# A change to a kernel

A Trainium2 kernel in raw Bass for eight cores. Each change is traced through the code before it is run; then its result is given, and at the end why.

## The inputs

From the reference program:

~~~python
kernel_name = 'mk_dlrm_tower_d1_rec_r8_9e8cac'
~~~

The reference program's inputs, by name, type and shape, before any split over the cores:

~~~text
dense_ctx: float32 [2048, 16]
ids: int32 [2048, 40]
tbl_0: float32 [12500, 32]
tbl_1: float32 [125000, 32]
tbl_2: float32 [12500, 32]
tbl_3: float32 [1250, 32]
tbl_4: float32 [125000, 32]
tbl_5: float32 [1250, 32]
tbl_6: float32 [1000, 32]
tbl_7: float32 [1250, 32]
tbl_8: float32 [1000, 32]
tbl_9: float32 [1250, 32]
tbl_10: float32 [1000, 32]
tbl_11: float32 [1000, 32]
tbl_12: float32 [1000, 32]
tbl_13: float32 [125000, 32]
tbl_14: float32 [125000, 32]
tbl_15: float32 [1000, 32]
tbl_16: float32 [12500, 32]
tbl_17: float32 [12500, 32]
tbl_18: float32 [1250, 32]
tbl_19: float32 [1000, 32]
tbl_20: float32 [12500, 32]
tbl_21: float32 [1000, 32]
tbl_22: float32 [1000, 32]
tbl_23: float32 [1000, 32]
tbl_24: float32 [125000, 32]
tbl_25: float32 [1000, 32]
tbl_26: float32 [12500, 32]
tbl_27: float32 [12500, 32]
tbl_28: float32 [125000, 32]
tbl_29: float32 [12500, 32]
tbl_30: float32 [12500, 32]
tbl_31: float32 [1000, 32]
tbl_32: float32 [1250, 32]
tbl_33: float32 [1000, 32]
tbl_34: float32 [12500, 32]
tbl_35: float32 [12500, 32]
tbl_36: float32 [1000, 32]
tbl_37: float32 [1000, 32]
tbl_38: float32 [12500, 32]
tbl_39: float32 [1000, 32]
W_top1: float32 [32, 512]
b_top1: float32 [512]
W_top2: float32 [512, 256]
b_top2: float32 [256]
W_top3: float32 [256, 1]
L0_rec_W: float32 [780, 32, 32]
L0_rec_dense_w: float32 [780, 16]
L0_rec_dense_b: float32 [16]
L0_rec_gamma: float32 [16]
L0_rec_beta: float32 [16]
~~~

## The kernel

This version passes the check below.

~~~python
from contextlib import ExitStack
import concourse.bass as bass
from concourse import mybir
F32 = mybir.dt.float32
F32R = mybir.dt.float32r
I32 = mybir.dt.int32
U16 = mybir.dt.uint16
ALU = mybir.AluOpType
ACT = mybir.ActivationFunctionType
CORES = 8
P = 128
BATCH = 2048
NB = BATCH // CORES
BT = NB // P
FIELDS = 40
E = 32
D = 16
LN_EPS = 0.001
HID1, HID2 = 512, 256
M1, M2 = HID1 // P, HID2 // P
CF = P // E
CHUNKS = FIELDS // CF
ALONE_WITH = {0: None, 2: None, 4: 2, 6: None, 8: 6}
BATCHES = [((0, 0),)]
for _J in range(1, CHUNKS):
    _slots = [(I, _J) for I in range(_J + 1)]
    if _J % 2 == 0:
        _slots.pop()
        if ALONE_WITH[_J] is not None:
            _slots += [(ALONE_WITH[_J], ALONE_WITH[_J]), (_J, _J)]
    BATCHES += [tuple(_slots[n:n + 2]) for n in range(0, len(_slots), 2)]
OPS = [[(r, I, J) for r in rs for I, J in slots if CF * I + r < CF * J + CF - 1] for slots in BATCHES for rs in ((0, 1), (2, 3))]
NO, N_BATCH = len(OPS), len(BATCHES)
FIRST_BATCH = [min(b for b in range(N_BATCH) if BATCHES[b][-1][1] == J) for J in range(CHUNKS)]
UNIT0 = [sum(len(us) for us in OPS[:o]) for o in range(NO)]
NU = sum(len(us) for us in OPS)
W_BLOCK0 = [J * (J + 1) // 2 for J in range(CHUNKS + 1)]
T_RING, PROD_RING, RED_LAG = 3, 6, 2
def tile_of(o, n):
    return (n + len(OPS[o - 1]) * (o % 2)) % CF
TILE_UNITS = [[UNIT0[o] + n for o in range(NO) for n in range(len(OPS[o])) if tile_of(o, n) == tile]
              for tile in range(CF)]
HOT_FIELDS = [6, 8, 10, 11, 12, 15, 19, 21, 22, 23, 25, 31, 33, 36, 37, 39, 3, 5, 7, 9]
GATHER_FIELDS = [f for f in range(FIELDS) if f not in HOT_FIELDS]
HOT_CHUNKS = (0, 1, 2, 4, 6)
GATHER_CHUNKS = (3, 5, 7, 8, 9)
HOT_K = {0: 8, 1: 8, 2: 8, 4: 8, 6: 10}
ONES = [(J, k) for J in HOT_CHUNKS for k in range(HOT_K[J])]
ONES_RING = 14
DVE_BEFORE = {
    (0, 0): 0, (0, 1): 0, (0, 2): 0, (0, 3): 0, (0, 4): 0, (0, 5): 0,
    (1, 0): 0, (1, 1): 0, (1, 2): 0, (1, 3): 0, (1, 4): 0, (1, 5): 0, (1, 6): 0,
    (2, 0): 2, (2, 1): 2, (2, 2): 2, (2, 3): 2, (2, 4): 2, (2, 5): 2,
    (4, 0): 4, (4, 2): 6, (4, 4): 7,
    (6, 0): 15, (6, 4): 17, (6, 8): 19,
}
ACT_ONES = [q for q, block in enumerate(ONES) if block not in DVE_BEFORE]
ROW_BLOCKS = max(HOT_K.values())
_FIELDS_OF = {J: (HOT_FIELDS[CF * HOT_CHUNKS.index(J):] if J in HOT_CHUNKS else GATHER_FIELDS[CF * GATHER_CHUNKS.index(J):])[:CF]
              for J in range(CHUNKS)}
ORDER = [f for J in range(CHUNKS) for f in _FIELDS_OF[J]]
TBL0 = {J: sum(CF * HOT_K[i] for i in HOT_CHUNKS if i < J) for J in HOT_CHUNKS}
TBL_BLOCKS = sum(CF * HOT_K[i] for i in HOT_CHUNKS)
W_CHUNKS = [0, 3, 5, 7, 8, CHUNKS]
W_PARTS = [(W_BLOCK0[a], W_BLOCK0[b]) for a, b in zip(W_CHUNKS, W_CHUNKS[1:])]
DW_CHUNKS = [0, 4, 6, 8, CHUNKS]
DW_PARTS = [(UNIT0[2 * FIRST_BATCH[a]], UNIT0[2 * FIRST_BATCH[b]] if b < CHUNKS else NU)
            for a, b in zip(DW_CHUNKS, DW_CHUNKS[1:])]
LOADS = [
    ('ids', 0), ('table', 0), ('ids', 1), ('w', 0), ('table', 1), ('ids', 2), ('table', 2), ('dw', 0), ('ident', 0),
    ('ids', 4), ('w', 1), ('gathered', 3), ('table', 4), ('ids', 6), ('dw', 1), ('w', 2),
    ('gathered', 5), ('table', 6), ('dw', 2), ('w', 3), ('gathered', 7), ('w', 4), ('dw', 3), ('const', 0),
]
ACT_COPIES = {2: 0, 4: 1}
ACT_LAST_COPIES = tuple(range(7, CHUNKS))
ACT_COLS = tuple(ACT_COPIES.values()) + ACT_LAST_COPIES
DVE_COLS = tuple(J for J in range(CHUNKS) if J not in ACT_COLS)
FIRST_SHARED = 13
SHARED = [2 * b + 1 for b in range(FIRST_SHARED, N_BATCH) if OPS[2 * b + 1][-1][0] == CF - 1]
GATHERS_LEFT = 8
COPY_RING = 3
PIECES = {b: [] for b in range(-1, N_BATCH)}
PIECES[-1] = [('pick', ONES.index((0, k))) for k in range(HOT_K[0])]
for _J in range(1, CHUNKS):
    _first, _count = FIRST_BATCH[_J - 1], FIRST_BATCH[_J] - FIRST_BATCH[_J - 1]
    if _J in GATHER_CHUNKS:
        PIECES[FIRST_BATCH[_J] - 1].append(('rows', _J))
    else:
        for _k in range(HOT_K[_J]):
            PIECES[_first + _k * _count // HOT_K[_J]].append(('pick', ONES.index((_J, _k))))
WARM_START, WARM_STATS, WARM_NORM = 22, 4, 3
def dlrm_tower(nc, dram, y_out):
    with ExitStack() as stack:
        def sb(name, shape, dt=F32):
            return stack.enter_context(nc.sbuf_tensor(name, shape, dt))
        def psum(name, shape):
            return stack.enter_context(nc.psum_tensor(name, shape, F32))
        def sem(name):
            return stack.enter_context(nc.semaphore(name))
        t_ps = psum("t_ps", [P, T_RING, 2, 2, NB])
        h_ps = psum("h_ps", [P, 512])
        plain_ps = psum("plain_ps", [P, 2, NB])
        w = sb("w", [P, W_BLOCK0[CHUNKS], P])
        dw = sb("dw", [P, NU * D])
        n_idx = len(GATHER_FIELDS) * BT
        idx = sb("idx", [P, n_idx + 2 * ROW_BLOCKS], I32)
        row_no = idx[:, n_idx:].bitcast(F32).rearrange("p (s k) -> p s k", s=2)
        x_rows = sb("x_rows", [P, len(GATHER_CHUNKS), BT, P])
        hot_ids = sb("hot_ids", [P, len(HOT_CHUNKS), CF * NB], U16)
        hot_tbl = sb("hot_tbl", [P, TBL_BLOCKS, E])
        hot_ones = sb("hot_ones", [P, ONES_RING, CF, NB])
        t_copy = sb("t_copy", [P, COPY_RING, 2, NB])
        one = sb("one", [P, 1])
        x_cols = sb("x_cols", [P, CHUNKS, NB])
        prod = sb("prod", [P, PROD_RING, CF, NB])
        ident = sb("ident", [P, P])
        warm = sb("warm", [P, NB], F32R)
        h_sb = sb("h_sb", [P, NB])
        sel_sb = sb("sel_sb", [P, D])
        sel_t = sb("sel_t", [D, P])
        centre = sb("centre", [D, P])
        sel_c = sb("sel_c", [P, P])
        stats = sb("stats", [P, BT, 6])
        mv = sb("mv", [P, BT, 2])
        eps = sb("eps", [P, 1])
        std = sb("std", [P, BT])
        inv = sb("inv", [P, BT])
        no_use, no_use2 = sb("no_use", [P, 1]), sb("no_use2", [P, 1])
        gamma_sb = sb("gamma_sb", [P, 1])
        cat_t = sb("cat_t", [P, NB])
        y_sb = sb("y_sb", [1, NB])
        b1_sb = sb("b1_sb", [P, M1])
        spare = hot_ones[:].rearrange("p q c b -> p (q c b)")
        a1 = spare[:, 0:M1 * NB].rearrange("p (m b) -> p m b", m=M1)
        a2 = spare[:, M1 * NB:(M1 + M2) * NB].rearrange("p (m b) -> p m b", m=M2)
        scaled, normed = [spare[:, (M1 + M2 + n) * NB:(M1 + M2 + n + 1) * NB] for n in (0, 1)]
        w2_sb = spare[:, 2048:2048 + M1 * HID2].rearrange("p (m h) -> p m h", m=M1)
        w1_sb = spare[:, 3072:3072 + P]
        b2_sb = sb("b2_sb", [P, M2])
        w3_sb = sb("w3_sb", [P, M2])
        s_ids = sem("s_ids")
        s_ident_in = sem("s_ident_in")
        s_dw = [sem(f"s_dw{n}") for n in range(len(DW_PARTS))]
        s_const = sem("s_const")
        s_hot_ids = {J: sem(f"s_hot_ids{J}") for J in HOT_CHUNKS}
        s_hot_tbl = {J: sem(f"s_hot_tbl{J}") for J in HOT_CHUNKS}
        s_ones_dve = sem("s_ones_dve")
        s_ones_act = sem("s_ones_act")
        s_far = sem("s_far")
        s_one = sem("s_one")
        s_sent = sem("s_sent")
        s_picked = sem("s_picked")
        s_w = [sem(f"s_w{n}") for n in range(len(W_PARTS))]
        s_x = {J: sem(f"s_x{J}") for J in GATHER_CHUNKS}
        s_warm = sem("s_warm")
        s_plain = sem("s_plain")
        s_cols_act = sem("s_cols_act")
        s_cols_dve = sem("s_cols_dve")
        s_t = sem("s_t")
        s_prod = sem("s_prod")
        s_t_copy = sem("s_t_copy")
        s_prod_pool = sem("s_prod_pool")
        s_red = sem("s_red")
        s_ones = sem("s_ones")
        s_h = sem("s_h")
        s_z = sem("s_z")
        s_eps = sem("s_eps")
        s_stats = sem("s_stats")
        s_var = sem("s_var")
        s_inv = sem("s_inv")
        s_centre = sem("s_centre")
        s_sel_c = sem("s_sel_c")
        s_centred = sem("s_centred")
        s_scaled = sem("s_scaled")
        s_inv_cols = sem("s_inv_cols")
        s_normed = sem("s_normed")
        s_std = sem("s_std")
        s_h1 = sem("s_h1")
        s_a1_act = sem("s_a1_act")
        s_a1_dve = sem("s_a1_dve")
        s_h2 = sem("s_h2")
        s_a2_act = sem("s_a2_act")
        s_a2_dve = sem("s_a2_dve")
        s_yps = sem("s_yps")
        s_y = sem("s_y")
        s_out = sem("s_out")
        CONSTS = [(sel_sb[:], "sel"), (sel_t[:], "sel_t"), (centre[:], "centre"), (gamma_sb[:], "gamma"),
                  (cat_t[:], "ctx_in"), (w1_sb, "w1"), (b1_sb[:], "b1"), (w2_sb, "w2"),
                  (b2_sb[:], "b2"), (w3_sb[:], "w3")]
        N_CONST = len(CONSTS)
        GATHERED = 16 * BT * CF
        def slots_of(o):
            n = len(OPS[o])
            if len(BATCHES[o // 2]) == 1:
                return t_ps[:, o % T_RING, 0:n, 0, :]
            return t_ps[:, o % T_RING].rearrange("p n s b -> p (n s) b")[:, 0:n, :]
        def shared_units(o):
            return sum(r == CF - 1 for r, _, _ in OPS[o]) if o in SHARED else 0
        t_banks = t_ps[:].rearrange("p o n s b -> p (o n) (s b)")
        z_ps = plain_ps[:, 0, 0:BT * D].rearrange("p (t d) -> p t d", d=D)
        sel_c_ps = plain_ps[:, 1, 0:P]
        centred_ps = t_banks[:, 0, 0:NB]
        inv_ps = t_banks[:, 1, 0:NB]
        h1_ps = [t_banks[:, 2 + m, 0:NB] for m in range(M1)]
        h2_ps = [[t_banks[:, 0, 0:P], t_banks[:, 1, 0:P]], [h_ps[:, 0:P], plain_ps[:, 0, 0:P]]]
        y_ps = [t_banks[0:1, 2, 0:P], t_banks[0:1, 3, 0:P]]
        def wait_cols(engine, n):
            if n - 1 in ACT_COLS:
                engine.wait_ge(s_cols_act, ACT_COLS.index(n - 1) + 1)
            else:
                engine.wait_ge(s_cols_dve, DVE_COLS.index(n - 1) + 1)
        block = stack.enter_context(nc.Block())
        def load(step, n):
            if step == 'ids':
                h = HOT_CHUNKS.index(n)
                nc.sync.dma_start(hot_ids[:, h, :], dram["hot_ids"][h]).then_inc(s_hot_ids[n], 16)
            elif step == 'gathered':
                nc.sync.wait_ge(s_x[n], GATHERED)
            elif step == 'ident':
                nc.sync.dma_start(ident[:, :], dram["ident"]).then_inc(s_ident_in, 16)
            elif step == 'table':
                b0, b1 = TBL0[n], TBL0[n] + CF * HOT_K[n]
                nc.sync.dma_start(hot_tbl[:, b0:b1, :].rearrange("p b e -> p (b e)"),
                                  dram["hot_tables"][:, b0 * E:b1 * E]).then_inc(s_hot_tbl[n], 16)
            elif step == 'w':
                g0, g1 = W_PARTS[n]
                nc.sync.dma_start(w[:, g0:g1, :].rearrange("p g c -> p (g c)"), dram["w"][:, g0 * P:g1 * P]).then_inc(s_w[n], 16)
            else:
                cols = slice(DW_PARTS[n][0] * D, DW_PARTS[n][1] * D)
                nc.sync.dma_start(dw[:, cols], dram["dw"][:, cols]).then_inc(s_dw[n], 16)
        @block.sync
        def _(sp):
            for step, n in LOADS:
                if step != 'const':
                    load(step, n)
                    continue
                sp.wait_ge(s_picked, len(ONES))
                for dst, src in CONSTS:
                    sp.dma_start(dst, dram[src]).then_inc(s_const, 16)
            sp.wait_ge(s_y, BT)
            sp.dma_start(y_out, y_sb[:, :]).then_inc(s_out, 16)
            sp.wait_ge(s_out, 16)
        @block.gpsimd
        def _(pool):
            def gather(at):
                n, t, c = at // (BT * CF), at // CF % BT, at % CF
                J = GATHER_CHUNKS[n]
                if at:
                    pool.wait_ge(s_sent, at)
                pool.indirect_dma_start(
                    x_rows[:, n, t, E * c:E * c + E], None, dram[f"tbl_{ORDER[CF * J + c]}"],
                    bass.IndirectOffsetOnAxis(ap=idx[:, at:at + 1], axis=0), engine_sem=s_sent,
                ).then_inc(s_x[J], 16)
            pool.wait_ge(s_ids, 16)
            for at in range(n_idx - GATHERS_LEFT):
                gather(at)
            for made, o in enumerate(SHARED):
                if made < GATHERS_LEFT:
                    gather(n_idx - GATHERS_LEFT + made)
                n, own, J = shared_units(o), len(OPS[o]) - shared_units(o), OPS[o][-1][2]
                if made == 0 or OPS[SHARED[made - 1]][-1][2] != J:
                    wait_cols(pool, J + 1)
                pool.wait_ge(s_t_copy, made + 1)
                pool.wait_ge(s_red, o + 1 - PROD_RING)
                xj = x_cols[:, J, :].rearrange("p (u b) -> p u b", u=1).to_broadcast([P, n, NB])
                nc.gpsimd.tensor_tensor(prod[:, o % PROD_RING, own:own + n, :], t_copy[:, made % COPY_RING, 0:n, :], xj,
                                        ALU.mult).then_inc(s_prod_pool, 1)
        @block.scalar
        def _(act):
            def copy_y(t):
                act.wait_ge(s_yps, t + 1)
                nc.scalar.activation(y_sb[:, t * P:t * P + P], y_ps[t], ACT.Copy).then_inc(s_y, 1)
            nc.scalar.dma_start(idx[:, :], dram["ids_in"]).then_inc(s_ids, 16)
            act.wait_ge(s_one, 1)
            nc.scalar.activation(no_use[:, :], one[:, :], ACT.Abs)
            act.wait_ge(s_ids, 16)
            for made, q in enumerate(ACT_ONES):
                J, k = ONES[q]
                if made in ACT_COPIES:
                    chunk = ACT_COPIES[made]
                    act.wait_ge(s_picked, ONES.index((chunk, HOT_K[chunk] - 1)) + 1)
                    nc.scalar.activation(x_cols[:, chunk, :], plain_ps[:, 0, :], ACT.Copy).then_inc(s_cols_act, 1)
                if made == 0 or ONES[ACT_ONES[made - 1]][0] != J:
                    act.wait_ge(s_hot_ids[J], 16)
                if q >= ONES_RING:
                    act.wait_ge(s_picked, q + 1 - ONES_RING)
                block = hot_ones[:, q % ONES_RING].rearrange("p c b -> p (c b)")
                nc.scalar.activation(block, hot_ids[:, HOT_CHUNKS.index(J), :], ACT.Abs,
                                     bias=row_no[:, 1, k:k + 1]).then_inc(s_far, 1)
                act.wait_ge(s_far, made + 1)
                nc.scalar.activation(block, block, ACT.Relu, bias=one[:, 0:1], scale=-1.0).then_inc(s_ones_act, 1)
            for J in range(BATCHES[FIRST_SHARED][-1][1], CHUNKS):
                for b in range(FIRST_BATCH[J], FIRST_BATCH[J + 1] if J + 1 < CHUNKS else N_BATCH):
                    if b == FIRST_BATCH[J] and J in ACT_LAST_COPIES:
                        act.wait_ge(s_plain, GATHER_CHUNKS.index(J) + 1)
                        nc.scalar.activation(x_cols[:, J, :], plain_ps[:, 0, :], ACT.Copy).then_inc(s_cols_act, 1)
                    o = 2 * b + 1
                    if o in SHARED:
                        n, copied = shared_units(o), SHARED.index(o)
                        act.wait_ge(s_t, o + 1)
                        if copied >= COPY_RING:
                            act.wait_ge(s_prod_pool, copied + 1 - COPY_RING)
                        nc.scalar.activation(t_copy[:, copied % COPY_RING, 0:n, :], t_ps[:, o % T_RING, 1, 0:n, :],
                                             ACT.Copy).then_inc(s_t_copy, 1)
                    if b == FIRST_BATCH[CHUNKS - 1] - 1:
                        act.wait_ge(s_eps, 1)
                        nc.scalar.activation(no_use2[:, :], eps[:, :], ACT.Sqrt)
            act.wait_ge(s_const, 16 * N_CONST)
            act.wait_ge(s_centre, 1)
            nc.scalar.activation(sel_c[:, :], sel_c_ps, ACT.Copy).then_inc(s_sel_c, 1)
            act.wait_ge(s_red, NO)
            nc.scalar.activation(h_sb[:, :], h_ps[:, 0:NB], ACT.Copy).then_inc(s_h, 1)
            act.wait_ge(s_var, 1)
            nc.scalar.activation(std[:, :], mv[:, :, 1], ACT.Sqrt, bias=eps[:, :]).then_inc(s_std, 1)
            for m in range(0, M1, 2):
                act.wait_ge(s_h1, m + 1)
                nc.scalar.activation(a1[:, m, :], h1_ps[m], ACT.Relu, bias=b1_sb[:, m:m + 1]).then_inc(s_a1_act, 1)
            for t in range(BT):
                act.wait_ge(s_h2, M2 * t + 1)
                nc.scalar.activation(a2[:, 0, t * P:t * P + P], h2_ps[t][0], ACT.Relu,
                                     bias=b2_sb[:, 0:1]).then_inc(s_a2_act, 1)
                if t:
                    copy_y(t - 1)
            copy_y(BT - 1)
        @block.vector
        def _(dve):
            nc.vector.memset(one[:, :], 1.0).then_inc(s_one, 1)
            nc.vector.memset(warm[:, :].bitcast(F32), 1.0).then_inc(s_warm, 1)
            nc.vector.memset(h_ps[:, 0:NB], 1.0).then_inc(s_ones, 1)
            nc.vector.memset(eps[:, :], LN_EPS).then_inc(s_eps, 1)
            def ones(q):
                J, k = ONES[q]
                if k == 0:
                    dve.wait_ge(s_hot_ids[J], 16)
                if q >= ONES_RING:
                    dve.wait_ge(s_picked, q + 1 - ONES_RING)
                nc.vector.tensor_scalar(hot_ones[:, q % ONES_RING].rearrange("p c b -> p (c b)"),
                                        hot_ids[:, HOT_CHUNKS.index(J), :], row_no[:, 0, k:k + 1], None,
                                        ALU.is_equal).then_inc(s_ones_dve, 1)
            dve.wait_ge(s_ids, 16)
            for o, units in enumerate(OPS):
                n, J = len(units) - shared_units(o), units[-1][2]
                for block, before in DVE_BEFORE.items():
                    if before == o:
                        ones(ONES.index(block))
                if o == 2 * FIRST_BATCH[J]:
                    if J in DVE_COLS:
                        if J in GATHER_CHUNKS:
                            dve.wait_ge(s_plain, GATHER_CHUNKS.index(J) + 1)
                        else:
                            dve.wait_ge(s_picked, ONES.index((J, HOT_K[J] - 1)) + 1)
                        nc.vector.tensor_copy(x_cols[:, J, :], plain_ps[:, 0, :]).then_inc(s_cols_dve, 1)
                    wait_cols(dve, J + 1)
                dve.wait_ge(s_t, o + 1)
                if o >= PROD_RING:
                    dve.wait_ge(s_red, o + 1 - PROD_RING)
                if units[0][2] == J:
                    xj = x_cols[:, J, :].rearrange("p (u b) -> p u b", u=1).to_broadcast([P, n, NB])
                    nc.vector.tensor_tensor(prod[:, o % PROD_RING, 0:n, :], slots_of(o)[:, 0:n, :], xj, ALU.mult).then_inc(s_prod, 1)
                    continue
                other = units[0][2]
                for u in range(0, n, 2):
                    last = nc.vector.tensor_tensor(prod[:, o % PROD_RING, u:u + 2, :], slots_of(o)[:, u:u + 2, :],
                                                   x_cols[:, other:J + 1:J - other, :], ALU.mult)
                last.then_inc(s_prod, 1)
            dve.wait_ge(s_z, 1)
            for t in range(BT):
                last = nc.vector.bn_stats(stats[:, t, :], z_ps[:, t, :])
            last.then_inc(s_stats, 1)
            dve.wait_ge(s_stats, 1)
            for t in range(BT):
                last = nc.vector.bn_aggr(mv[:, t, :], stats[:, t, :])
            last.then_inc(s_var, 1)
            dve.wait_ge(s_const, 16 * N_CONST)
            dve.wait_ge(s_centred, 1)
            nc.vector.tensor_scalar(scaled, centred_ps, gamma_sb[:, 0:1], None, ALU.mult).then_inc(s_scaled, 1)
            dve.wait_ge(s_std, 1)
            nc.vector.reciprocal(inv[:, :], std[:, :]).then_inc(s_inv, 1)
            dve.wait_ge(s_scaled, 1)
            dve.wait_ge(s_inv_cols, 1)
            nc.vector.tensor_tensor(normed, inv_ps, scaled, ALU.mult).then_inc(s_normed, 1)
            for m in range(1, M1, 2):
                dve.wait_ge(s_h1, m + 1)
                nc.vector.tensor_scalar(a1[:, m, :], h1_ps[m], b1_sb[:, m:m + 1], 0.0, ALU.add, ALU.max).then_inc(s_a1_dve, 1)
            for t in range(BT):
                dve.wait_ge(s_h2, M2 * t + 2)
                nc.vector.tensor_scalar(a2[:, 1, t * P:t * P + P], h2_ps[t][1], b2_sb[:, 1:2], 0.0, ALU.add,
                                        ALU.max).then_inc(s_a2_dve, 1)
        @block.tensor
        def _(pe):
            def keep_up(n, spare):
                for _ in range(n):
                    nc.tensor.matmul(spare, warm[:, 0:P], warm[:, :], start=True, stop=True)
            def pick(q):
                J, k = ONES[q]
                if k == 0:
                    pe.wait_ge(s_hot_tbl[J], 16)
                    if J:
                        wait_cols(pe, J)
                if (J, k) in DVE_BEFORE:
                    pe.wait_ge(s_ones_dve, sum(block in DVE_BEFORE for block in ONES[:q + 1]))
                else:
                    pe.wait_ge(s_ones_act, ACT_ONES.index(q) + 1)
                for c in range(CF):
                    last = nc.tensor.matmul(plain_ps[E * c:E * c + E, 0, :], hot_tbl[:, TBL0[J] + c * HOT_K[J] + k, :],
                                            hot_ones[:, q % ONES_RING, c, :], start=(k == 0), stop=(k == HOT_K[J] - 1),
                                            tile_position=(0, E * c))
                last.then_inc(s_picked, 1)
            def rows(J):
                if J == GATHER_CHUNKS[0]:
                    pe.wait_ge(s_ident_in, 16)
                wait_cols(pe, J)
                pe.wait_ge(s_x[J], GATHERED)
                for t in range(BT):
                    last = nc.tensor.transpose(plain_ps[:, 0, t * P:t * P + P], x_rows[:, GATHER_CHUNKS.index(J), t, :],
                                               ident[:, :])
                last.then_inc(s_plain, 1)
            def interact(b):
                slots = BATCHES[b]
                J, newest = slots[-1][1], max(I for I, _ in slots)
                pair = (2 * b, 2 * b + 1)
                for n, (first, _) in enumerate(W_PARTS):
                    if b == FIRST_BATCH[J] and W_BLOCK0[J] == first:
                        pe.wait_ge(s_w[n], 16)
                wait_cols(pe, newest + 1)
                for slot, of in enumerate(slots):
                    for o in pair:
                        if slot == 0 and o >= T_RING:
                            pe.wait_ge(s_prod, o + 1 - T_RING)
                            if o - T_RING in SHARED:
                                pe.wait_ge(s_t_copy, SHARED.index(o - T_RING) + 1)
                        for r in [r for r, I, J_of in OPS[o] if (I, J_of) == of]:
                            rows = slice(E * r, E * r + E)
                            last = nc.tensor.matmul(t_ps[:, o % T_RING, r % 2, slot, :], w[rows, W_BLOCK0[of[1]] + of[0], :],
                                                    x_cols[rows, of[0], :], start=True, stop=True, tile_position=(E * r, 0))
                        if slot == len(slots) - 1:
                            last.then_inc(s_t, 1)
            def reduce(o):
                pe.wait_ge(s_prod, o + 1)
                if o == 0:
                    pe.wait_ge(s_ones, 1)
                for part, (first, _) in enumerate(DW_PARTS):
                    if UNIT0[o] == first:
                        pe.wait_ge(s_dw[part], 16)
                for n in range(len(OPS[o])):
                    if o in SHARED and n == len(OPS[o]) - shared_units(o):
                        pe.wait_ge(s_prod_pool, SHARED.index(o) + 1)
                    u, tile = UNIT0[o] + n, tile_of(o, n)
                    last = nc.tensor.matmul(h_ps[E * tile:E * tile + D, 0:NB], dw[:, u * D:u * D + D],
                                            prod[:, o % PROD_RING, n, :], start=(u == TILE_UNITS[tile][0]),
                                            stop=(u == TILE_UNITS[tile][-1]), tile_position=(0, E * tile))
                last.then_inc(s_red, 1)
            def pieces(b):
                for piece, n in PIECES[b]:
                    if piece == 'pick':
                        pick(n)
                    else:
                        rows(n)
            pe.wait_ge(s_warm, 1)
            keep_up(WARM_START, plain_ps[:, 1, :])
            for b in range(N_BATCH):
                if b == 0:
                    pieces(-1)
                interact(b)
                if b >= RED_LAG:
                    reduce(2 * (b - RED_LAG))
                    reduce(2 * (b - RED_LAG) + 1)
                pieces(b)
            pe.wait_ge(s_const, 16 * N_CONST)
            wait_cols(pe, CHUNKS)
            nc.tensor.matmul(sel_c_ps, sel_t[:, :], centre[:, :], start=True, stop=True).then_inc(s_centre, 1)
            for o in range(2 * (N_BATCH - RED_LAG), NO):
                reduce(o)
            def output(t):
                for m in range(M2):
                    pe.wait_ge(s_a2_dve if m else s_a2_act, t + 1)
                    last = nc.tensor.matmul(y_ps[t], w3_sb[:, m:m + 1], a2[:, m, t * P:t * P + P],
                                            start=(m == 0), stop=(m == M2 - 1))
                last.then_inc(s_yps, 1)
            def first_layer(m, values, start):
                rows = slice(2 * D * m, 2 * D * m + 2 * D)
                return nc.tensor.matmul(h1_ps[m], w1_sb[rows, :], values[rows, :], start=start, stop=not start,
                                        tile_position=(2 * D * m, 0))
            for m in range(M1):
                first_layer(m, cat_t, True)
            pe.wait_ge(s_sel_c, 1)
            pe.wait_ge(s_h, 1)
            for t in range(BT):
                last = nc.tensor.matmul(z_ps[:, t, :], h_sb[:, t * P:t * P + P], sel_sb[:, :], start=True, stop=True)
            last.then_inc(s_z, 1)
            nc.tensor.matmul(centred_ps, sel_c[:, :], h_sb[:, :], start=True, stop=True).then_inc(s_centred, 1)
            keep_up(WARM_STATS, h_ps[:, NB:2 * NB])
            pe.wait_ge(s_inv, 1)
            for t in range(BT):
                last = nc.tensor.matmul(inv_ps[:, t * P:t * P + P], inv[:, t:t + 1].to_broadcast([P, P]), ident[:, :],
                                        start=True, stop=True)
            last.then_inc(s_inv_cols, 1)
            keep_up(WARM_NORM, h_ps[:, NB:2 * NB])
            pe.wait_ge(s_normed, 1)
            for m in range(M1):
                first_layer(m, normed, False).then_inc(s_h1, 1)
            for t in range(BT):
                rows = slice(t * P, t * P + P)
                for q in range(M1):
                    if t == 0:
                        pe.wait_ge(s_a1_dve if q % 2 else s_a1_act, q // 2 + 1)
                    for m in range(M2):
                        last = nc.tensor.matmul(h2_ps[t][m], w2_sb[:, q, m * P:m * P + P], a1[:, q, rows],
                                                start=(q == 0), stop=(q == M1 - 1))
                        if q == M1 - 1:
                            last.then_inc(s_h2, 1)
                if t:
                    output(t - 1)
            output(BT - 1)
def kernel(**inputs):
    import numpy as np
    from concourse.bass_utils import run_bass_kernel_spmd
    nc = bass.Bass("TRN2", target_bir_lowering=False)
    x = {n: np.ascontiguousarray(a) for n, a in inputs.items()}
    assert all(x[f"tbl_{f}"].shape[0] <= P * HOT_K[J] for J in HOT_CHUNKS for f in _FIELDS_OF[J])
    ids = x["ids"][:, ORDER].reshape(CORES, BT, P, CHUNKS, CF)
    low = np.ascontiguousarray(ids).view(np.uint16)[..., 0::2]
    low = low.reshape(CORES, BT, P, CHUNKS, CF)
    hot_ids = low[:, :, :, list(HOT_CHUNKS)].transpose(0, 3, 4, 1, 2).reshape(CORES, len(HOT_CHUNKS), 1, CF * NB)
    hot_ids = np.repeat(hot_ids, P, axis=2)
    ids = ids[:, :, :, list(GATHER_CHUNKS)].transpose(0, 2, 3, 1, 4).reshape(CORES, P, len(GATHER_FIELDS) * BT)
    beta = np.broadcast_to(x["L0_rec_beta"].reshape(D, 1), (CORES, D, NB))
    ctx = np.tile(np.concatenate([beta, x["dense_ctx"].reshape(CORES, NB, D).transpose(0, 2, 1)], axis=1), (1, M1, 1))
    pair = {}
    for i in range(FIELDS):
        for j in range(i + 1, FIELDS):
            pair[i, j] = len(pair)
    w = np.zeros((CF, E, W_BLOCK0[CHUNKS], CF, E), np.float32)
    dw_units = np.zeros((CF, NU, D), np.float32)
    for o, units in enumerate(OPS):
        for n, (r, I, J) in enumerate(units):
            for c in range(CF):
                if CF * I + r < CF * J + c:
                    a, b = ORDER[CF * I + r], ORDER[CF * J + c]
                    p = pair[min(a, b), max(a, b)]
                    w[r, :, W_BLOCK0[J] + I, c] = x["L0_rec_W"][p] if a < b else x["L0_rec_W"][p].T
                    dw_units[c, UNIT0[o] + n] = x["L0_rec_dense_w"][p]
    dw = np.repeat(dw_units.reshape(CF, NU * D), E, axis=0)
    hot_tables = np.zeros((TBL_BLOCKS, P, E), np.float32)
    for J in HOT_CHUNKS:
        for c, f in enumerate(_FIELDS_OF[J]):
            rows = np.zeros((HOT_K[J] * P, E), np.float32)
            rows[:x[f"tbl_{f}"].shape[0]] = x[f"tbl_{f}"]
            b0 = TBL0[J] + c * HOT_K[J]
            hot_tables[b0:b0 + HOT_K[J]] = rows.reshape(HOT_K[J], P, E)
    hot_tables = hot_tables.transpose(1, 0, 2).reshape(P, TBL_BLOCKS * E)
    row_no = np.arange(P * ROW_BLOCKS, dtype=np.float32).reshape(ROW_BLOCKS, P).T
    row_no = np.ascontiguousarray(np.concatenate([row_no, -row_no], axis=1))
    sel = np.zeros((P, D), np.float32)
    for r in range(CF):
        sel[E * r:E * r + D] = np.eye(D, dtype=np.float32)
    sel[D] = x["L0_rec_dense_b"]
    centre, gamma = np.zeros((D, P), np.float32), np.zeros((P, 1), np.float32)
    for m in range(M1):
        centre[:, 2 * D * m:2 * D * m + D] = np.eye(D) - 1 / D
        gamma[2 * D * m:2 * D * m + D, 0] = x["L0_rec_gamma"].reshape(D)
    shared = {
        **{f"tbl_{f}": x[f"tbl_{f}"] for f in GATHER_FIELDS}, "hot_tables": hot_tables,
        "w": w.reshape(P, -1), "dw": dw, "sel": sel, "sel_t": sel.T, "centre": centre,
        "gamma": gamma,
        "w1": x["W_top1"].reshape(2 * D, M1, P).transpose(1, 0, 2).reshape(P, P), "b1": x["b_top1"].reshape(M1, P).T,
        "w2": x["W_top2"].reshape(M1, P, HID2).transpose(1, 0, 2), "b2": x["b_top2"].reshape(M2, P).T,
        "w3": x["W_top3"].reshape(M2, P).T, "ident": np.eye(P, dtype=np.float32),
    }
    shared = {n: np.ascontiguousarray(a) for n, a in shared.items()}
    by_core = [{**shared, "ids_in": np.ascontiguousarray(np.concatenate([ids[c], row_no.view(np.int32)], axis=1)),
                "hot_ids": np.ascontiguousarray(hot_ids[c]), "ctx_in": np.ascontiguousarray(ctx[c])}
               for c in range(CORES)]
    dram = {n: nc.dram_tensor(f"{n}_dram", a.shape, mybir.dt.from_np(a.dtype), kind="ExternalInput").ap()
            for n, a in by_core[0].items()}
    y = nc.dram_tensor("y", (1, NB), F32, kind="ExternalOutput").ap()
    dlrm_tower(nc, dram, y)
    r = run_bass_kernel_spmd(nc, [{f"{n}_dram": a for n, a in arrays.items()} for arrays in by_core],
                             core_ids=list(range(CORES)))
    return np.concatenate([r.results[c]["y"].reshape(NB, 1) for c in range(CORES)])
~~~

## The check

Each version is built for the chip and then run in the instruction-level simulator with its race detector on. The run must end, and the outputs must be finite and agree with the reference within bounds. A version can fail by a data race, a semaphore race, a deadlock, NaN or inf, wrong values, a read of memory that it has not written, or a refusal by the build. The simulator fills memory that was never written with NaN and refuses most reads of bytes that still belong to an earlier tile.

## Change 1, to the kernel above

~~~diff
--- before.py
+++ after.py
@@ -29,7 +29,9 @@
         if ALONE_WITH[_J] is not None:
             _slots += [(ALONE_WITH[_J], ALONE_WITH[_J]), (_J, _J)]
     BATCHES += [tuple(_slots[n:n + 2]) for n in range(0, len(_slots), 2)]
-OPS = [[(r, I, J) for r in rs for I, J in slots if CF * I + r < CF * J + CF - 1] for slots in BATCHES for rs in ((0, 1), (2, 3))]
+ROWS = ((0, 3), (1, 2))
+BANK = {r: n for rs in ROWS for n, r in enumerate(rs)}
+OPS = [[(r, I, J) for r in rs for I, J in slots if CF * I + r < CF * J + CF - 1] for slots in BATCHES for rs in ROWS]
 NO, N_BATCH = len(OPS), len(BATCHES)
 FIRST_BATCH = [min(b for b in range(N_BATCH) if BATCHES[b][-1][1] == J) for J in range(CHUNKS)]
 UNIT0 = [sum(len(us) for us in OPS[:o]) for o in range(NO)]
@@ -50,7 +52,7 @@
 DVE_BEFORE = {
     (0, 0): 0, (0, 1): 0, (0, 2): 0, (0, 3): 0, (0, 4): 0, (0, 5): 0,
     (1, 0): 0, (1, 1): 0, (1, 2): 0, (1, 3): 0, (1, 4): 0, (1, 5): 0, (1, 6): 0,
-    (2, 0): 2, (2, 1): 2, (2, 2): 2, (2, 3): 2, (2, 4): 2, (2, 5): 2,
+    (2, 0): 0, (2, 1): 0, (2, 2): 0, (2, 3): 0, (2, 4): 0, (2, 5): 0,
     (4, 0): 4, (4, 2): 6, (4, 4): 7,
     (6, 0): 15, (6, 4): 17, (6, 8): 19,
 }
@@ -67,28 +69,28 @@
 DW_PARTS = [(UNIT0[2 * FIRST_BATCH[a]], UNIT0[2 * FIRST_BATCH[b]] if b < CHUNKS else NU)
             for a, b in zip(DW_CHUNKS, DW_CHUNKS[1:])]
 LOADS = [
-    ('ids', 0), ('table', 0), ('ids', 1), ('w', 0), ('table', 1), ('ids', 2), ('table', 2), ('dw', 0), ('ident', 0),
+    ('ids', 0), ('table', 0), ('ids', 1), ('table', 1), ('w', 0), ('ids', 2), ('table', 2), ('dw', 0), ('ident', 0),
     ('ids', 4), ('w', 1), ('gathered', 3), ('table', 4), ('ids', 6), ('dw', 1), ('w', 2),
     ('gathered', 5), ('table', 6), ('dw', 2), ('w', 3), ('gathered', 7), ('w', 4), ('dw', 3), ('const', 0),
 ]
-ACT_COPIES = {2: 0, 4: 1}
+ACT_COPIES = {3: 0, 5: 1}
 ACT_LAST_COPIES = tuple(range(7, CHUNKS))
 ACT_COLS = tuple(ACT_COPIES.values()) + ACT_LAST_COPIES
 DVE_COLS = tuple(J for J in range(CHUNKS) if J not in ACT_COLS)
-FIRST_SHARED = 13
-SHARED = [2 * b + 1 for b in range(FIRST_SHARED, N_BATCH) if OPS[2 * b + 1][-1][0] == CF - 1]
-GATHERS_LEFT = 8
+FIRST_SHARED = 19
+SHARED = [2 * b for b in range(FIRST_SHARED, N_BATCH) if OPS[2 * b][-1][0] == CF - 1]
 COPY_RING = 3
 PIECES = {b: [] for b in range(-1, N_BATCH)}
-PIECES[-1] = [('pick', ONES.index((0, k))) for k in range(HOT_K[0])]
-for _J in range(1, CHUNKS):
+PIECES[-1] = [('pick', ONES.index((J, k))) for J in (0, 1) for k in range(HOT_K[J])]
+PIECES[0] = [('pick', ONES.index((2, k))) for k in range(HOT_K[2])]
+for _J in range(3, CHUNKS):
     _first, _count = FIRST_BATCH[_J - 1], FIRST_BATCH[_J] - FIRST_BATCH[_J - 1]
     if _J in GATHER_CHUNKS:
         PIECES[FIRST_BATCH[_J] - 1].append(('rows', _J))
     else:
         for _k in range(HOT_K[_J]):
             PIECES[_first + _k * _count // HOT_K[_J]].append(('pick', ONES.index((_J, _k))))
-WARM_START, WARM_STATS, WARM_NORM = 22, 4, 3
+WARM_START, WARM_STATS, WARM_NORM = 30, 4, 3
 def dlrm_tower(nc, dram, y_out):
     with ExitStack() as stack:
         def sb(name, shape, dt=F32):
@@ -204,6 +206,8 @@
         h1_ps = [t_banks[:, 2 + m, 0:NB] for m in range(M1)]
         h2_ps = [[t_banks[:, 0, 0:P], t_banks[:, 1, 0:P]], [h_ps[:, 0:P], plain_ps[:, 0, 0:P]]]
         y_ps = [t_banks[0:1, 2, 0:P], t_banks[0:1, 3, 0:P]]
+        def picked_ps(J):
+            return t_ps[:, 2, 0, 0, :] if J == 1 else plain_ps[:, 0, :]
         def wait_cols(engine, n):
             if n - 1 in ACT_COLS:
                 engine.wait_ge(s_cols_act, ACT_COLS.index(n - 1) + 1)
@@ -252,11 +256,9 @@
                     bass.IndirectOffsetOnAxis(ap=idx[:, at:at + 1], axis=0), engine_sem=s_sent,
                 ).then_inc(s_x[J], 16)
             pool.wait_ge(s_ids, 16)
-            for at in range(n_idx - GATHERS_LEFT):
+            for at in range(n_idx):
                 gather(at)
             for made, o in enumerate(SHARED):
-                if made < GATHERS_LEFT:
-                    gather(n_idx - GATHERS_LEFT + made)
                 n, own, J = shared_units(o), len(OPS[o]) - shared_units(o), OPS[o][-1][2]
                 if made == 0 or OPS[SHARED[made - 1]][-1][2] != J:
                     wait_cols(pool, J + 1)
@@ -279,7 +281,7 @@
                 if made in ACT_COPIES:
                     chunk = ACT_COPIES[made]
                     act.wait_ge(s_picked, ONES.index((chunk, HOT_K[chunk] - 1)) + 1)
-                    nc.scalar.activation(x_cols[:, chunk, :], plain_ps[:, 0, :], ACT.Copy).then_inc(s_cols_act, 1)
+                    nc.scalar.activation(x_cols[:, chunk, :], picked_ps(chunk), ACT.Copy).then_inc(s_cols_act, 1)
                 if made == 0 or ONES[ACT_ONES[made - 1]][0] != J:
                     act.wait_ge(s_hot_ids[J], 16)
                 if q >= ONES_RING:
@@ -289,12 +291,12 @@
                                      bias=row_no[:, 1, k:k + 1]).then_inc(s_far, 1)
                 act.wait_ge(s_far, made + 1)
                 nc.scalar.activation(block, block, ACT.Relu, bias=one[:, 0:1], scale=-1.0).then_inc(s_ones_act, 1)
-            for J in range(BATCHES[FIRST_SHARED][-1][1], CHUNKS):
+            for J in range(ACT_LAST_COPIES[0], CHUNKS):
                 for b in range(FIRST_BATCH[J], FIRST_BATCH[J + 1] if J + 1 < CHUNKS else N_BATCH):
                     if b == FIRST_BATCH[J] and J in ACT_LAST_COPIES:
                         act.wait_ge(s_plain, GATHER_CHUNKS.index(J) + 1)
                         nc.scalar.activation(x_cols[:, J, :], plain_ps[:, 0, :], ACT.Copy).then_inc(s_cols_act, 1)
-                    o = 2 * b + 1
+                    o = 2 * b
                     if o in SHARED:
                         n, copied = shared_units(o), SHARED.index(o)
                         act.wait_ge(s_t, o + 1)
@@ -395,14 +397,14 @@
                 J, k = ONES[q]
                 if k == 0:
                     pe.wait_ge(s_hot_tbl[J], 16)
-                    if J:
-                        wait_cols(pe, J)
+                    if J >= 2:
+                        wait_cols(pe, 1 if J == 2 else J)
                 if (J, k) in DVE_BEFORE:
                     pe.wait_ge(s_ones_dve, sum(block in DVE_BEFORE for block in ONES[:q + 1]))
                 else:
                     pe.wait_ge(s_ones_act, ACT_ONES.index(q) + 1)
                 for c in range(CF):
-                    last = nc.tensor.matmul(plain_ps[E * c:E * c + E, 0, :], hot_tbl[:, TBL0[J] + c * HOT_K[J] + k, :],
+                    last = nc.tensor.matmul(picked_ps(J)[E * c:E * c + E, :], hot_tbl[:, TBL0[J] + c * HOT_K[J] + k, :],
                                             hot_ones[:, q % ONES_RING, c, :], start=(k == 0), stop=(k == HOT_K[J] - 1),
                                             tile_position=(0, E * c))
                 last.then_inc(s_picked, 1)
@@ -431,7 +433,7 @@
                                 pe.wait_ge(s_t_copy, SHARED.index(o - T_RING) + 1)
                         for r in [r for r, I, J_of in OPS[o] if (I, J_of) == of]:
                             rows = slice(E * r, E * r + E)
-                            last = nc.tensor.matmul(t_ps[:, o % T_RING, r % 2, slot, :], w[rows, W_BLOCK0[of[1]] + of[0], :],
+                            last = nc.tensor.matmul(t_ps[:, o % T_RING, BANK[r], slot, :], w[rows, W_BLOCK0[of[1]] + of[0], :],
                                                     x_cols[rows, of[0], :], start=True, stop=True, tile_position=(E * r, 0))
                         if slot == len(slots) - 1:
                             last.then_inc(s_t, 1)
~~~

### Trace

1. The diff, in order.
- `OPS` now pairs rows (0,3) in even ops and (1,2) in odd ops. `BANK` maps 0,1→0 and 3,2→1.
- `DVE_BEFORE` moves the chunk 2 blocks to op 0.
- `LOADS` swaps `('w', 0)` and `('table', 1)`.
- `ACT_COPIES` becomes {3:0, 5:1}.
- `FIRST_SHARED` becomes 19, and `SHARED` takes even ops. `GATHERS_LEFT` goes, so Pool does all gathers first.
- `PIECES[-1]` holds the picks of chunks 0 and 1, and `PIECES[0]` those of chunk 2. `WARM_START` becomes 30.
- `picked_ps(1)` is `t_ps[:, 2, 0, 0, :]`. The ACT copy and the pick matmul use it, and `wait_cols` in `pick` changes.
- The ACT late loop starts at chunk 7 with `o = 2 * b`. `interact` uses `BANK[r]`.

2. Batches per chunk J=0..9 number 1,1,1,2,3,3,3,4,5,5, so `N_BATCH` = 28, `NO` = 56, and the first batches are 0,1,2,3,5,8,11,14,18,23. Does `slots_of` still match the unit order? Batch 0: op 0 is [(0,0,0)] at bank index 0. Op 1 is rows 1 and 2, at indices 0 and 1. Batch 1: op 2 is r0:(0,1),(1,1), r3:(0,1), so n=3, laid out (row, slot) with only the last entry missing. Op 3 is n=4. Batch 27: op 54 has n=3, the same way. After batch 0, which has one slot, every diagonal stands in the second slot unless both slots are diagonal, so no hole forms in the middle.

3. Mixed batches 7 ((2,2),(4,4)) and 22 ((6,6),(8,8)): the even op has r0 twice, n=2; the odd op has r1 twice and r2 twice, n=4. The DVE loop `for u in range(0, n, 2)` takes row pairs against `x_cols[:, other:J + 1:J - other, :]`. Both slots' columns line up.

4. Can two row tiles write one bank together? Bank `(o % 3, BANK[r])` receives one r per op, in both slots. Op o+3 uses another row there, but waits `s_prod` ≥ o+1 for op o. The PSUM page of the Trainium skill warns about different row tiles in one bank; here a completed read stands between them.

5. Does every op have a `last` of its own for `s_t`? The even op always has row 0 in the final slot, and the odd op has rows 1 and 2. One increment per op, even first, so the count o+1 holds.

6. Chunk 1's new accumulator is bank 4. Who else touches it? Warmups use bank 7 and `interact(0)` uses ops 0 and 1, banks 0 to 3. Op 2 is the first to write bank 4, with no `s_prod` wait because 2 < `T_RING`. Could it overwrite chunk 1 before ACT reads it? `interact(1)` has slots (0,1),(1,1), newest = 1, so `wait_cols(pe, 2)` waits `s_cols_act` ≥ 2, the increment of the very copy that reads bank 4. It is closed by that wait. Each quadrant has its own `start=(k == 0)`, so the bits are clean. The copy waits `s_picked` ≥ 16, after the last pick of the chunk.

7. Bank 7: chunk 2 picks, q16–23, overwrite chunk 0. `wait_cols(pe, 1)` gives `s_cols_act` ≥ 1, the chunk 0 copy. `rows(3)` in `PIECES[2]` waits `wait_cols(pe, 3)`, the DVE copy of chunk 2. While ACT reads bank 7 for chunk 0, PE may write banks 4 and then 0 to 3: `interact(0)` itself needs `s_cols_act` ≥ 1. While ACT reads bank 4, PE writes banks 0–3 or 7, and DVE may read banks 0–3. No shared bank.

8. Deadlock over the 14-slot ones ring? DVE before op 0 makes q0–5, 8–14, 16–21; q14 needs `s_picked` ≥ 1 and q21 needs ≥ 8. ACT makes q6, q7, then q15 (≥ 2), and copies chunk 0 at made=3 (≥ 8). It then makes q22 (≥ 9) and q23 (≥ 10), and copies chunk 1 at made=5 (≥ 16). PE picks 0 to 15 ask for no column copy, only q6, q7, q15 from ACT and DVE blocks up to q14. So picks reach 16, both copies run, and `interact(0)` and the chunk 2 picks follow with q22 and q23 already made. DVE at op 4 waits `s_picked` ≥ 24, reached in `PIECES[0]`, before `interact(1)`.

9. Later blocks: ACT q31 needs 18, q41 needs 28. Pick 27 needs earlier ACT blocks and the DVE copy of chunk 3 at op 6. DVE (6,0) at op 15 needs 19. The DVE order equals the `ONES` order, so the `s_ones_dve` sums hold. ids 2 is loaded without a preceding wait on the sync queue.

10. `SHARED` is 38, 40, 42, 46, 48, 50, 52, 54. Op 44 ends in row 0 and is excluded. ACT copies `t_ps[:, o % T_RING, 1, 0:n, :]`, bank index 1, now row 3: n=2, or n=1 for op 54. DVE reads units 0:2, bank index 0, so no bank is shared between the two readers. Pool fills `own:own + n`, 2:4 or 2:3. `prod` is complete before the matching `s_prod_pool` wait in `reduce`.

11. Release of shared banks: `interact(20)`, op 41, has o−3 = 38 and waits `s_t_copy` ≥ 1. ACT on op 38 waits `s_t` ≥ 39, met by batch 19. The fourth copy (op 46) waits `s_prod_pool` ≥ 1; Pool on op 38 needs `s_red` ≥ 33, and reduces through op 35 follow `interact(19)`. Chunk 8's columns come from ACT at batch 18, ahead of its copies. No cycle.

12. The ACT late loop from J=7 covers batches 14 to 27 and copies 7, 8, 9 in `ACT_COLS` order. The range it dropped, J=6, would have had no copy and no shared op. The `Sqrt` preload at batch 22 is still reached.

13. Gathers: 40 in order, each after `s_sent` ≥ at, to distinct regions; Pool waits for nothing from PE in them. The removed interleaving carried no wait that other code needs.

14. `reduce`: does the row change upset accumulation? `tile_of` uses the even op's new length, e.g. batch 1: tiles 0,1,2 then 3,0,1,2. `TILE_UNITS` uses the same function and ascends, so start and stop fit. Host `dw_units` uses `OPS` and `UNIT0`; `w` is indexed by r. Units per batch are unchanged, so `DW_PARTS` keeps its borders. The `s_ones` wait at op 0 still precedes every start.

15. Tail: `h1_ps` on banks 2–5 is written after all reduces, which imply every DVE read, and every ACT read through `s_prod_pool`. Operand kinds are legal: ACT reads PSUM, and Pool touches SBUF only.

16. Weighing: the riskiest new access is op 2's unguarded-looking write to bank 4 after chunk 1's picks. It is closed by `wait_cols(pe, newest + 1)` in `interact(1)`. The ring counts and shared banks close as well, and the forecast is a pass.

Verdict before the run: it passes the check (chance of passing: 92 in 100).

### Result

The version passed the check. It also gave the right result on a Trainium2 chip.

## Why change 1 passed

A near version failed with a data race:

~~~text
PsumBankConflict: PSUM bank conflict (core 0): Activation READ(plain_ps) and the earlier PE WRITE(plain_ps) both use PSUM bank 7, partitions 0-31, and nothing orders them: the earlier instruction is PE instruction #71 and engine Activation is only synchronized with PE instructions through #62.
Prior Instruction I-702 :  PE Matmult out=[dt.float32@plain_ps_set+256:[[512, 32], [1, 256]]] in=[dt.float32@hot_ones_set+10240:[[14336, 128], [1, 256]], dt.float32@hot_tbl_set+1088:[[5376, 128], [1, 32]]] start_tensor_calc=False stop_tensor_calc=False tile_size=(128, 32) tile_position=(0, 0) 
[cut]
~~~

From that version to this one (the hunks that bear on the fault; 4 others are left out):

~~~diff
--- before.py
+++ after.py
@@ -207,4 +207,6 @@
         h2_ps = [[t_banks[:, 0, 0:P], t_banks[:, 1, 0:P]], [h_ps[:, 0:P], plain_ps[:, 0, 0:P]]]
         y_ps = [t_banks[0:1, 2, 0:P], t_banks[0:1, 3, 0:P]]
+        def picked_ps(J):
+            return t_ps[:, 2, 0, 0, :] if J == 1 else plain_ps[:, 0, :]
         def wait_cols(engine, n):
             if n - 1 in ACT_COLS:
@@ -280,5 +282,5 @@
                     chunk = ACT_COPIES[made]
                     act.wait_ge(s_picked, ONES.index((chunk, HOT_K[chunk] - 1)) + 1)
-                    nc.scalar.activation(x_cols[:, chunk, :], plain_ps[:, chunk % 2, :], ACT.Copy).then_inc(s_cols_act, 1)
+                    nc.scalar.activation(x_cols[:, chunk, :], picked_ps(chunk), ACT.Copy).then_inc(s_cols_act, 1)
                 if made == 0 or ONES[ACT_ONES[made - 1]][0] != J:
                     act.wait_ge(s_hot_ids[J], 16)
@@ -403,5 +405,5 @@
                     pe.wait_ge(s_ones_act, ACT_ONES.index(q) + 1)
                 for c in range(CF):
-                    last = nc.tensor.matmul(plain_ps[E * c:E * c + E, J % 2, :], hot_tbl[:, TBL0[J] + c * HOT_K[J] + k, :],
+                    last = nc.tensor.matmul(picked_ps(J)[E * c:E * c + E, :], hot_tbl[:, TBL0[J] + c * HOT_K[J] + k, :],
                                             hot_ones[:, q % ONES_RING, c, :], start=(k == 0), stop=(k == HOT_K[J] - 1),
                                             tile_position=(0, E * c))
~~~

The easiest place to break is the early overlap. PE now picks chunk 1 with no column wait (`if J >= 2:`) while ACT may still copy chunk 0 out of bank 7. What keeps it right is `return t_ps[:, 2, 0, 0, :] if J == 1 else plain_ps[:, 0, :]`, which puts chunk 1 in bank 4.

The near version used `plain_ps[:, J % 2, :]`: other columns, same 2 KiB bank. Its message fits exactly. `plain_ps_set+256` is the odd half; `hot_ones_set+10240` is ring slot 10, and `hot_tbl_set+1088` is table block 34, so the write is chunk 1, k=2, c=0. 30 warm matmuls plus 8·4 picks give 62, the point ACT was synchronized to, and #71 is nine later. The reader is ACT's chunk 0 copy: its wait `s_picked` ≥ 8 ends at the eighth pick, while the chunk 1 copy waits for 16.

The deciding rule comes from the message and the PSUM page alike: two engines on one bank and quadrant must be ordered, even at disjoint columns.

Bank 4 is in turn released by `wait_cols(pe, newest + 1)` in `interact(1)`, which is `s_cols_act` ≥ 2, before op 2 writes it. Chunk 2's return to bank 7 waits for the chunk 0 copy.

The trace in hindsight. The forecast was right. Step 6 decided it together with step 7: bank 4 for chunk 1, freed by `s_cols_act` ≥ 2.

Step 7 has one false clause: "PE may write banks 4 and then 0 to 3" while ACT reads bank 7 for chunk 0. Only bank 4 can be written then, since `interact(0)` waits for that copy, as the same sentence goes on to say; the conclusion stands.

The other numbers recount correctly: 28 batches, ring waits 8, 9, 10, 18, 19 and 28, eight shared ops from 38 to 54, `s_red` ≥ 33. The pass and the right result on the chip settle the doubts over the ones ring, the row regrouping and the shared-op waits. No step rested on left-out lines.

To carry over. When a change lets PE start the next accumulation before another engine has copied the last one out, compute the bank of both regions: separate columns of one 2 KiB bank are not separation. Then find the wait that frees the newly borrowed bank before its regular writer arrives.
